# A change to a kernel

A Trainium2 kernel in raw Bass. Each change is traced through the code before it is run; then its result is given, and at the end why.

## The kernel

This version passes the check below. Parts that the changes do not touch are left out, as marked.

~~~python
from contextlib import ExitStack
import numpy as np
import concourse.bass as bass
from concourse import mybir
F32 = mybir.dt.float32
F32R = mybir.dt.float32r
BF16 = mybir.dt.bfloat16
F16 = mybir.dt.float16
ALU = mybir.AluOpType
ACT = mybir.ActivationFunctionType
AX = mybir.AxisListType.X
P = 128
B, T, D = 2, 512, 512
H, G, HD = 32, 8, 16
REP = H // G
KT = D // P
TT = T // P
FF = (1792, 1376)
FT = tuple(-(-f // P) for f in FF)
QUADS = H // 4
SLOTS = 2 * QUADS
JOBS = 10
PHASES = ((0, 0), (0, 1), (1, 0), (1, 1))
HALF = D // 2
VW = HD + 1
QROWS = 6 * HD
MROWS = QROWS + 3
Q_PARTS = (0, 0, 1, 0, 1, 2)
K_PARTS = (0, 1, 0, 2, 1, 0)
SCALE = 1.0 / HD ** 0.5
EPS = 1e-5
LOWEST = -3.0e38
LAST_JOB = (3, 7, 9)
def score_blocks(i):
    if i < 4:
        return ((i, 3, 0),)
    if i < 8:
        return ((i - 4, 2, 0), (i - 4, 0, 3 * P))
    return ((2 * i - 16, 1, 0), (2 * i - 15, 1, 2 * P))
def trans_blocks(i):
    if i < 4:
        return ((i, 0, 0),)
    if i < 8:
        return ((i - 4, 1, 0), (i - 4, 3, 3 * P))
    return ((2 * i - 16, 2, 0), (2 * i - 15, 2, 2 * P))
PV_BLOCKS = (tuple((j, 0, j, 0) for j in range(4)),
             tuple((j, 1, 4 + j, 0) for j in range(4)) + tuple((j, 3, 4 + j, 3 * P) for j in range(4)),
             tuple((j, 2, 8 + j // 2, j % 2 * 2 * P) for j in range(4)))
def pv_of_job(j):
    return j // JOBS, sum(j % JOBS > last for last in LAST_JOB)
RAW, SPLIT, HSPLIT, PRING, SRING = 2, 3, 3, 11, 3
TWICE_IN_A_ROW = (("k", 0, 0), ("v", 0, 0))
def chunk_table():
    names = []
    for l in range(2):
        names += [("q", l, m) for m in range(4)]
        names += [("k", l, m) for m in range(1 if l == 0 else 4)]
        names += [("v", l, m) for m in range(1 if l == 0 else 4)]
        for f in range(FT[l]):
            names += [("g", l, f), ("u", l, f)]
        names += [("o", l, nh, c) for nh in range(2) for c in range(2)]
        names += [("d", l, nh, c) for nh in range(2) for c in range(-(-FT[l] // 2))]
    return {n: i for i, n in enumerate(names)}
PE_US = {"xtr": 0.45, "ctr": 0.45, "proj": 2.6, "v0": 5.1, "v1": 2.62, "out": 1.31, "S": 0.22,
         "Mt": 0.1, "T": 0.22, "PV": 0.95, "otr": 0.45}
ACT_US = {"whi": 0.52, "root": 1.5, "root2": 1.5, "xhi": 0.6, "chi": 0.48, "qhi": 0.48,
          "qmid": 0.52, "tanh": 0.48, "exp": 0.5, "oev": 0.5, "hhi": 0.52}
DVE_US = {"stats": 3.0, "rstd": 1.7, "rstd2": 1.2, "xn": 0.34, "xlo": 0.66, "clo": 0.6, "qres": 0.6,
          "vsum": 0.6, "gsum": 0.6, "hmul": 0.6, "xadd": 0.6, "smax": 0.7, "mrow": 0.15,
          "norm": 0.75, "hlo": 0.65}
POOL_US = {"msplit": 1.4, "wlo": 1.25, "qlo": 1.2, "xbias": 1.25, "mask": 0.42}
SP_US = {"wload": 0.45, "losave": 0.45, "loback": 0.45, "qkout": 0.45, "qkin": 2.7, "mout": 0.45, "min": 0.45, "store": 0.45, "bo1": 0.45}
US = {"pe": PE_US, "act": ACT_US, "dve": DVE_US, "pool": POOL_US, "sp": SP_US}
SIGNAL = {"pe": 0.18, "act": 0.16, "dve": 0.24, "pool": 0.16, "sp": 0.1}
TRANSFER = 2.0
EARLY = 4.0
LATE = 3.0
LOAD_AHEAD = 17.0
LEAD_JOBS = 0
HEADS = (10, 0, 0, 7)
CTX_AT = 3
QK_AT = 0
S_AT, S_SPAN = 0.0, 0.7
MT_AT = 0.75
T_AT, T_SPAN = 0.1, 0.8
PV_AT = (0.55, 0.95, 1.1)
OTR_AT = 1.2
LN_EVERY = 2
LN_SLOTS = (9, 9, 10, 10)
V_SLOTS = (11, 13)
NEAR = 0.05
X_LOADED = (4.0, 7.0)
NEVER = 1e9
def plan():
    line = {e: [] for e in US}
    saved = {}
    busy = {e: [] for e in US}
    table = chunk_table()
    state = {"t": 0.0, "chunk": 0, "g": 0, "acc": 0, "ring": 0, "qk": 0, "hs": 0, "tj": 0, "gate": 0}
    end = {}
    def gap(engine, ready, cost):
        lane = busy[engine]
        i = len(lane)
        while i and lane[i - 1][1] > ready:
            i -= 1
        while i < len(lane) and lane[i][0] < ready + cost:
            ready = max(ready, lane[i][1])
            i += 1
        return ready
    def place(engine, ready, *step):
        cost = US[engine][step[0]]
        start = gap(engine, max(ready, 0.0), cost)
        busy[engine].append((start, start + cost))
        busy[engine].sort()
        line[engine].append((start, len(line[engine]), step))
        return start + cost + SIGNAL[engine]
    def pe_step(ready, *step):
        start = max(state["t"], ready)
        line["pe"].append((start, len(line["pe"]), step))
        state["t"] = start + PE_US[step[0]]
        return state["t"] + SIGNAL["pe"]
    def take(name):
        state[name] += 1
        return state[name] - 1
    def at(*name):
        return end.get(name if len(name) > 1 else name[0], NEVER)
    def after(*name):
        return end.get(name if len(name) > 1 else name[0], 0.0)
    def freed(ring, n, depth):
        return at(ring, n - depth) if n >= depth else 0.0
    def chunk_ready(again):
        c = state["chunk"]
        load = max(after("raw", c - RAW), state["t"] - LOAD_AHEAD)
        whi = gap("act", max(load + TRANSFER, after("used", c - SPLIT)), ACT_US["whi"])
        if again:
            return max(whi + ACT_US["whi"] + SIGNAL["act"], after("used", c - SPLIT) + SP_US["loback"] + TRANSFER)
        return gap("pool", whi + ACT_US["whi"] + SIGNAL["act"], POOL_US["wlo"]) + POOL_US["wlo"] + SIGNAL["pool"]
    def chunk(name):
        c, at = take("chunk"), table[name]
        load = place("sp", max(after("raw", c - RAW), state["t"] - LOAD_AHEAD), "wload", c, at)
        whi = place("act", max(load + TRANSFER, after("used", c - SPLIT)), "whi", c)
        if at in saved:
# ... lines 143 to 152 left out
    def ln_stats(l, b):
        ready = after("x_final", l - 1, b) if l else X_LOADED[b]
        stats = place("dve", max(ready, after("ln_scratch")), "stats", l, b)
        done = end["stats", l, b, "x"] = place("dve", place("act", stats, "root", l, b), "rstd", l, b)
        if l == 0:
            done = end["stats", l, b, "n"] = place("dve", place("act", done, "root2", l, b), "rstd2", l, b)
        end["ln_scratch"] = done
    def ln_tile(l, b, kind, slot, tt):
        g = take("g")
        xn = place("dve", max(at("stats", l, b, kind), after("xtr")), "xn", l, b, kind, tt, g)
        e = end["xtr"] = pe_step(max(xn, after("g", g - 2)), "xtr", g, l, b, kind, tt)
        hi = place("act", max(e, after("x_read", slot)), "xhi", g, kind, slot, tt)
        end["g", g] = end["x", slot] = place("dve", hi, "xlo", g, kind, slot, tt)
    def xn_ready(l, b, kind):
        ready = max(at("stats", l, b, kind), after("xtr"))
        return ready if ready == NEVER else gap("dve", ready, DVE_US["xn"]) + DVE_US["xn"] + SIGNAL["dve"]
    def ctx_tile(ph, slot, kt):
        g = take("g")
        e = pe_step(max(after("norm"), after("g", g - 2)), "ctr", g, kt)
        if kt == KT - 1:
            end["ctr", ph] = e
        hi = place("act", max(e, after("x_read", slot)), "chi", g, slot, kt)
        end["g", g] = end["x", slot] = place("dve", hi, "clo", g, slot, kt)
    def proj_ready(xslot, *name):
        return max(after("g", state["g"] - 2), at("x", xslot), chunk_ready(table[name] in saved))
    def proj(name, xslot, m):
        g, c = take("g"), chunk(name)
        e = pe_step(max(after("g", g - 2), at("x", xslot), end["split", c]), "proj", c, g, xslot, m)
        end["used", c] = end["x_read", xslot] = e
        return g, e
# ... lines 183 to 196 left out
    def qk_ready(kind, l, m, xslot, octet):
        last = 2 * octet - 3
        if kind == "k" and l:
            last = {8: 7, 9: 15}.get(octet, last)
        if (kind == "q" and octet >= 2 or kind == "k" and l) and at("T", last) == NEVER:
            return NEVER
        return proj_ready(xslot, kind, l, m)
# ... lines 204 to 221 left out
    def v_ready(l, xslot, part):
        a = state["acc"]
        again = table[("v", l, part * (1 + l))] in saved
        return max(freed("acc", a, 2), freed("acc", a + 1, 2), at("x", xslot), chunk_ready(again))
    def ffn_job(l, xslot, f, which):
        m = min(P, FF[l] - f * P)
        g, e = proj((which, l, f), xslot, m)
        if which == "g":
            n = take("gate")
            done = place("act", max(e, after("gate", n - 2)), "tanh", n, g, m)
            end["g", g] = end["gsum", n] = place("dve", done, "gsum", n, g, m)
        else:
            n = state["gate"] - 1
            free = max(e, end["gsum", n], after("h_used"))
            end["g", g] = end["gate", n] = end["h"] = place("dve", free, "hmul", n, g, f, m)
    def out_ready(l, slot, nh, kind, tile, i, first):
        r = max(freed("acc", state["acc"], 2), freed("acc", state["acc"] + 1, 2)) if first else 0.0
        r = max(r, at("x", slot) if kind == "o" else after("h"))
        if i == 0:
            r = max(r, chunk_ready(table[(kind, l, nh, tile // 2)] in saved))
        if kind == "d":
            hi = gap("act", max(end["h"], after("h_slot", state["hs"] - HSPLIT)), ACT_US["hhi"])
            r = max(r, gap("dve", hi + ACT_US["hhi"] + SIGNAL["act"], DVE_US["hlo"]) + DVE_US["hlo"] + SIGNAL["dve"])
        return r
    def out_tile(l, b, slot, nh, kind, tile, i, first, last, chunk_done):
        ready, rows, h = 0.0, P, -1
        if first:
# ... lines 249 to 254 left out
        ready = max(ready, end["split", w], at("x", slot) if kind == "o" else 0.0)
# ... lines 256 to 284 left out
    def score_ready(u, i):
        if u >= 2 and at("msplit", u - 2) == NEVER:
            return NEVER
        return max(after("ring", state["ring"] - SRING), at("q", u // 2),
                   at("k", u // 2 if u >= 2 * QUADS else 0), at("k", 4) if u < 2 * QUADS else 0.0)
    def score(u, i):
        r = take("ring")
        operands = max(at("q", u // 2), at("k", u // 2 if u >= 2 * QUADS else 0))
        e = pe_step(max(after("ring", r - SRING), operands), "S", r, u, i)
        end["ring", r] = place("dve", max(e, after("msplit", u - 2)), "smax", r, u, i)
        if i == JOBS - 1:
            end["msplit", u] = place("pool", max(end["ring", r], after("Mt", u - 2)), "msplit", u)
    def mtrans_ready(u):
        return max(after("ring", state["ring"] - SRING), at("msplit", u))
    def mtrans(u):
        r = take("ring")
        e = end["Mt", u] = pe_step(max(after("ring", r - SRING), end["msplit", u]), "Mt", r, u)
        done = end["ring", r] = place("dve", max(e, after("mout", u - 2)), "mrow", r, u)
        done = end["mout", u] = place("sp", max(done, after("min", u - 2)), "mout", u) + TRANSFER
        end["min", u] = place("sp", max(done, after("T", u - 4)), "min", u) + TRANSFER
    def p_freed(j):
        return at("PV", *pv_of_job(j - PRING)) if j >= PRING else 0.0
    def trans_ready(u, i):
        return max(after("ring", state["ring"] - SRING), at("min", u), p_freed(state["tj"]) - 0.4)
    def trans(u, i):
        r, j = take("ring"), take("tj")
        e = end["T", u] = pe_step(max(after("ring", r - SRING), at("min", u)), "T", r, j, u, i)
        if i < JOBS - 1:
            end["T", u] = NEVER
        done = end["ring", r] = place("act", max(e, p_freed(j)), "exp", r, j, i)
        end["p", j] = place("pool", done, "mask", j, i)
    def pv_ready(u, s):
        v = max(at("v", 0, 0), at("v", 0, 1)) if u < 2 * QUADS else at("v", *PHASES[u // QUADS])
        return max(v, at("p", JOBS * u + LAST_JOB[s]), at("oev", u - 1) if u else 0.0)
    def pv(u, s):
        e = end["PV", u, s] = pe_step(pv_ready(u, s), "PV", u, s)
        if s == 2:
            end["oev", u] = place("act", max(e, after("otr", u - 1)), "oev", u)
    def otr_ready(u):
        first = after("ctr", u // QUADS - 1) if u % QUADS == 0 and u >= QUADS else 0.0
        if u % QUADS == 0 and u >= QUADS and at("ctr", u // QUADS - 1) == NEVER:
            return NEVER
        return max(at("oev", u), after("g", state["g"] - 2), first)
    def otr(u):
        g = take("g")
        e = end["otr", u] = pe_step(max(at("oev", u), after("g", g - 2)), "otr", g, u)
        end["g", g] = end["norm"] = end["norm", u] = place("dve", e, "norm", u, g)
    def w_ln(l, b, kind, slot, stats):
        w = [(0.1, lambda: at("x_final", l - 1, b) if l else 0.0, lambda: ln_stats(l, b))] if stats else []
        return w + [(0.5, lambda: max(xn_ready(l, b, kind), after("g", state["g"] - 2)),
                     lambda tt=tt: ln_tile(l, b, kind, slot, tt)) for tt in range(TT)]
    def w_v(l, b, xslot):
        return [(2.6 if l == 0 else 5.2, lambda part=part: NEVER if (l, b) == (1, 1) and at("PV", 2 * QUADS - 1, 2) == NEVER
                 else v_ready(l, xslot, part), lambda part=part: v_job(l, b, xslot, part)) for part in range(1 + l)]
    def w_qk(kind, l, b, m, xslot, octet):
        return [(2.6, lambda: qk_ready(kind, l, m, xslot, octet), lambda: qk_job(kind, l, b, m, xslot, octet))]
    def w_octet(ph, o, xslot):
        l, b = PHASES[ph]
        return [w for kind in ("qk" if l else "q") for w in w_qk(kind, l, b, o, xslot, 4 * ph + o)]
    def w_ffn(l, xslot):
        return [(2.6, lambda f=f, w=w: proj_ready(xslot, w, l, f), lambda f=f, w=w: ffn_job(l, xslot, f, w))
                for f in range(FT[l]) for w in "gu"]
    def w_ctx(ph, slot):
        return [(0.9, lambda: max(at("norm", QUADS * ph + QUADS - 1), after("g", state["g"] - 2)),
                 lambda kt=kt: ctx_tile(ph, slot, kt)) for kt in range(KT)]
# ... lines 350 to 362 left out
                w[HEADS[ph] + CTX_AT:HEADS[ph] + CTX_AT] = w_ctx(ph, slot)
            halves += w
        return halves
    ln_1, ln_n = w_ln(0, 1, "x", 1, True), w_ln(0, 0, "n", 1, False)
    q, k0, k1 = w_octet(0, 0, 0), w_qk("k", 0, 0, 0, 0, 0), w_qk("k", 0, 1, 0, 1, 4)
    prologue = (w_ln(0, 0, "x", 0, True) + ln_1[:1] + q + ln_1[1:3] + k0 + ln_1[3:] + k1
                + w_v(0, 1, 1) + ln_n[:1] + w_v(0, 0, 0) + ln_n[1:])
    ffn00 = w_ffn(0, 1)
    fill = list(prologue)
    starts = [sum(c for c, _, _ in fill)]
    starts += [starts[0] + 1.3 * LEAD_JOBS]
    head, ffn00 = ffn00[:LEAD_JOBS], ffn00[LEAD_JOBS:]
    fill += head
    starts.append(sum(c for c, _, _ in fill))
    def out_then_ln(w, ln):
        cut = len(w) - 4 * LN_EVERY
        out = w[:cut]
        for i in range(4):
            out += w[cut + i * LN_EVERY:cut + (i + 1) * LN_EVERY] + ln[i:i + 1]
        return out
# ... lines 383 to 398 left out
        for slot, w in zip(V_SLOTS, w_v(1, ph - 1, ph - 1)):
# ... lines 400 to 436 left out
        can = fill[0][1]() if fill else NEVER
# ... lines 438 to 460 left out
    return {e: [s for _, _, s in sorted(x, key=lambda x: x[:2])] for e, x in line.items()}
def numbered(steps, *kinds):
    out = {}
    for s in steps:
        if s[0] in kinds:
            out[s] = len(out) + 1
    return out
def by(numbers, *at):
    return {tuple(s[i] for i in at) if len(at) > 1 else s[at[0]]: n for s, n in numbers.items()}
def two_layers(nc, x_in, weights, qk_bias, ln_w, bv, bo0, bo1, qk_scratch, m_scratch, lo_scratch, out):
    steps = plan()
    PE, SE, VE, GP, SP = (steps[e] for e in ("pe", "act", "dve", "pool", "sp"))
# ... lines 473 to 480 left out
    def kept_before(c):
        mine = [n for old, n in kept.items() if old < c and old % SPLIT == c % SPLIT]
        return max(mine) if mine else None
    n_g_made, n_acc_made, n_chunk_used, n_out_used, count = {}, {}, {}, {}, 0
# ... lines 485 to 494 left out
        elif s[0] in ("v1", "out"):
# ... lines 496 to 525 left out
    n_xbias_l0 = max(n_xbias[s[1]] for s in GP if s[0] == "xbias" and s[2] == 0)
    n_tanh = by(numbered(SE, "tanh"), 1)
    n_xhi = by(numbered(SE, "xhi", "chi"), 1)
    n_hhi = by(numbered(SE, "hhi"), 1)
    n_hlo = by(numbered(VE, "hlo"), 1)
    n_xn = by(numbered(VE, "xn"), 5)
    n_stats = by(numbered(VE, "stats", "rstd", "rstd2"), 0, 1, 2)
    n_root = by(numbered(SE, "root", "root2"), 0, 1, 2)
    arrival, qk_read, seen = {}, {}, {}
    for s in SP:
# ... lines 536 to 547 left out
    with ExitStack() as ctx:
        def sb(name, shape, dt):
            return ctx.enter_context(nc.sbuf_tensor(name, shape, dt))
        def sem(name):
            return ctx.enter_context(nc.semaphore(name))
# ... lines 553 to 562 left out
        k_op = sb("k_op", [MROWS, 2, 8, T], BF16)
# ... lines 564 to 569 left out
        xn = sb("xn", [P, D], F32)
        gate = sb("gate", [P, 2, T], F32)
        causal = sb("causal", [P, 512], BF16)
        ident = sb("ident", [P, P], F32)
        ident16 = sb("ident16", [P, P], BF16)
# ... lines 575 to 584 left out
        mv = sb("mv", [P, B, TT, 2], F32)
        ve = sb("ve", [P, TT], F32)
        ms = sb("ms", [P, TT], F32)
        root = sb("root", [P, TT], F32)
        root2 = sb("root2", [P, TT], F32)
        newton = sb("newton", [P, TT], F32)
        rstd = sb("rstd", [P, B, TT], F32)
        rstd_n = sb("rstd_n", [P, B, TT], F32)
        s_ring = [ctx.enter_context(nc.psum_tensor(f"s_ring{i}", [P, 512], F32)) for i in range(SRING)]
        g_ring = [ctx.enter_context(nc.psum_tensor(f"g_ring{i}", [P, 512], F32)) for i in range(2)]
        acc = [ctx.enter_context(nc.psum_tensor(f"acc{i}", [P, 512], F32)) for i in range(2)]
        pv_ps = ctx.enter_context(nc.psum_tensor("pv_ps", [P, 512], F32))
# ... lines 597 to 602 left out
        consts_made = sem("consts_made")
        ones_made = sem("ones_made")
# ... lines 605 to 608 left out
        msplit_done = sem("msplit_done")
        qhi_done, qmid_done, qlo_done = sem("qhi_done"), sem("qmid_done"), sem("qlo_done")
        tanh_done, xhi_done = sem("tanh_done"), sem("xhi_done")
        hhi_done, hlo_done = sem("hhi_done"), sem("hlo_done")
        xn_done, stats_done, root_done = sem("xn_done"), sem("stats_done"), sem("root_done")
        dve_chain, pool_chain = sem("dve_chain"), sem("pool_chain")
        qk_out = [sem(f"qk_out{i}") for i in range(2)]
        q_here = [sem(f"q_here{i}") for i in range(2)]
        k_here = [sem(f"k_here{i}") for i in range(2)]
        m_out = [sem(f"m_out{i}") for i in range(2)]
        m_here = [sem(f"m_here{i}") for i in range(2)]
        xbias_done = sem("xbias_done")
        stored = sem("stored")
        block = ctx.enter_context(nc.Block())
        hmul_of_gate = {s[1]: g_free[s] for s in VE if s[0] == "hmul"}
        gsum_of_gate = {s[1]: g_free[s] for s in VE if s[0] == "gsum"}
        qk_g = {s[1]: s[2] for s in SE if s[0] == "qhi"}
        xtr_made = {n_xn[s[1]]: n_g_made[s[1]] for s in PE if s[0] == "xtr"}
        x_final = {}
        for s in VE:
            if s[0] == "xadd":
                x_final[(s[2], s[3])] = max(n_xbias[s[1]], x_final.get((s[2], s[3]), 0))
# ... lines 631 to 633 left out
        rest_before, before = {}, None
# ... lines 635 to 668 left out
        def k_slot_and_head(u, j):
            head = 4 * (u % QUADS) + j
            if u < 2 * QUADS:
                return u // QUADS, head // REP
            return u // 2 % 2, head % 8
        def v_head(u, j):
            l, b = PHASES[u // QUADS]
            head = 4 * (u % QUADS) + j
            if l == 1:
                return b, head
            from_batch, group = head // REP % 2, b * (G // 2) + head // (2 * REP)
            return 1, G * from_batch + group
        first_loads = [s for s in SP if s[0] == "wload" and s[1] < RAW]
        @block.sync
        def _(sp):
            def load_weights(s):
                _, c, at = s
                if c >= RAW:
                    if c - RAW in n_split:
                        sp.wait_ge(split_done, n_split[c - RAW])
                    else:
                        sp.wait_ge(whi_done, n_whi[c - RAW])
                sp.dma_start(w_raw[:, c % RAW, :], weights[at]).then_inc(raw_here[c % RAW], 16)
# ... lines 692 to 703 left out
            for s in SP:
# ... lines 705 to 713 left out
                elif kind == "loback":
                    _, c, at, first = s
                    sp.wait_ge(work_done, n_chunk_used[c - SPLIT])
                    sp.wait_ge(lo_kept[first % SPLIT], kept[first])
                    if kept_before(c) is not None:
                        sp.wait_ge(lo_kept[c % SPLIT], kept_before(c))
                    sp.dma_start(w_lo[:, c % SPLIT, :].bitcast(F32), lo_scratch[at]
                                 ).then_inc(lo_back[c % SPLIT], 16)
                elif kind == "qkout":
                    n = s[1]
                    sp.wait_ge(qlo_done, n_qlo[n])
                    if n >= 2:
                        for what, slot, count in qk_read[n - 2]:
                            sp.wait_ge((q_here if what == "q" else k_here)[slot], count)
                    sp.dma_start(qk_scratch[n % 2], qk_parts[:, n % 2, :, :]).then_inc(qk_out[n % 2], 16)
                elif kind == "qkin":
# ... lines 730 to 775 left out
        def _(pool):
            chain = [0]
            def link(ins):
                chain[0] += 1
                ins.then_inc(pool_chain, 1)
                pool.wait_ge(pool_chain, chain[0])
            link(pool.memset(ident[:, :], 0.0))
            pool.affine_select(out=ident[:, :], in_=ident[:, :], compare_op=ALU.not_equal, fill=1.0,
                               base=0, pattern=[[-1, P]], channel_multiplier=1).then_inc(consts_made, 1)
            link(pool.memset(ident16[:, :], 0.0))
            pool.affine_select(out=ident16[:, :], in_=ident16[:, :], compare_op=ALU.not_equal, fill=1.0,
                               base=0, pattern=[[-1, P]], channel_multiplier=1).then_inc(consts_made, 1)
            link(pool.memset(causal[:, :], 0.0))
            pool.affine_select(out=causal[:, 512 - P:], in_=causal[:, 512 - P:], compare_op=ALU.is_ge,
                               fill=LOWEST, base=0, pattern=[[-1, P]], channel_multiplier=1
                               ).then_inc(consts_made, 1)
            for s in GP:
                kind = s[0]
                if kind == "wlo":
                    c = s[1]
                    pool.wait_ge(whi_done, n_whi[c])
                    if kept_before(c) is not None:
                        pool.wait_ge(lo_kept[c % SPLIT], kept_before(c))
                    pool.tensor_tensor(w_lo[:, c % SPLIT, :], w_raw[:, c % RAW, :],
                                       w_hi[:, c % SPLIT, :].bitcast(F32), ALU.subtract
                                       ).then_inc(split_done, 1)
                elif kind == "qlo":
                    n = s[1]
                    pool.wait_ge(qmid_done, n_qmid[n])
                    pool.tensor_tensor(qk_parts[:, n % 2, 2, :], rest[:, :], qk_parts[:, n % 2, 1, :],
                                      ALU.subtract).then_inc(qlo_done, 1)
                elif kind == "msplit":
                    u = s[1]
# ... lines 809 to 820 left out
                elif kind == "xbias":
# ... lines 822 to 826 left out
                    bias = bo_all[:, nh * HALF:(nh + 1) * HALF].unsqueeze(1).to_broadcast([P, 2, HALF])
                    pool.tensor_tensor(dst, dst, bias, ALU.add).then_inc(xbias_done, 1)
                else:
                    _, j, i = s
# ... lines 831 to 842 left out
        def _(act):
            for s in SE:
# ... lines 845 to 864 left out
                elif kind == "tanh":
                    _, n, g, m = s
                    act.wait_ge(work_done, n_g_made[g])
                    if n >= 2:
                        act.wait_ge(g_freed, hmul_of_gate[n - 2])
                    act.activation(gate[0:m, n % 2, :], g_ring[g % 2][0:m, :], ACT.Tanh, scale=0.5
                                   ).then_inc(tanh_done, 1)
                elif kind in ("xhi", "chi"):
                    g = s[1]
                    act.wait_ge(work_done, n_g_made[g])
                    if x_last_read[g] is not None:
                        act.wait_ge(work_done, x_last_read[g])
# ... lines 877 to 880 left out
                    else:
# ... lines 882 to 885 left out
                        if what == "x":
                            act.activation(dst, ps, ACT.Copy).then_inc(xhi_done, 1)
                        else:
                            for kt in range(KT):
# ... lines 890 to 892 left out
                elif kind == "qhi":
                    _, n, g, what, l, m = s
                    act.wait_ge(work_done, n_g_made[g])
                    if n >= 2:
                        act.wait_ge(qk_out[n % 2], 16 * (n // 2))
                    if n == 0:
                        act.wait_ge(consts_here, 48)
                    act.activation(qk_parts[:, n % 2, 0, :], g_ring[g % 2][:, :], ACT.Identity,
                                   bias=biases[:, l, "qk".index(what), m:m + 1]).then_inc(qhi_done, 1)
                elif kind == "qmid":
                    n = s[1]
# ... lines 904 to 912 left out
                elif kind == "root":
                    _, l, b = s
                    act.wait_ge(stats_done, n_stats[("stats", l, b)])
                    act.activation(root[:, :], ve[:, :], ACT.Sqrt).then_inc(root_done, 1)
                elif kind == "root2":
                    _, l, b = s
                    act.wait_ge(stats_done, n_stats[("rstd", l, b)])
                    act.activation(root2[:, :], ms[:, :], ACT.Sqrt).then_inc(root_done, 1)
                else:
                    raise AssertionError(kind)
        @block.vector
        def _(dve):
            chain = [0]
            def link(ins):
                chain[0] += 1
                ins.then_inc(dve_chain, 1)
                dve.wait_ge(dve_chain, chain[0])
                return chain[0]
            def inverse_root(dst, value, rooted):
                link(dve.reciprocal(dst, rooted))
                link(dve.tensor_tensor(newton[:, :], dst, dst, ALU.mult))
                link(dve.tensor_tensor(newton[:, :], newton[:, :], value, ALU.mult))
                link(dve.tensor_scalar(newton[:, :], newton[:, :], -0.5, 1.5, ALU.mult, ALU.add))
                return dve.tensor_tensor(dst, dst, newton[:, :], ALU.mult)
            dve.memset(k_op[QROWS:MROWS, :, :, :], 1.0)
            dve.memset(pv_ps[:, :], 0.0)
            dve.memset(v_op[:, :, :, :, HD:VW].rearrange("p s t h c -> p (s t h) c"), 1.0
                       ).then_inc(ones_made, 1)
            for s in VE:
                kind = s[0]
                if kind == "stats":
                    _, l, b = s
                    if l == 1:
                        dve.wait_ge(xbias_done, x_final[(0, b)])
                    for tt in range(TT):
                        if l == 0:
# ... lines 949 to 953 left out
                    link(last)
                    dve.tensor_scalar(ve[:, :], mv[:, b, :, 1], EPS, None, ALU.add).then_inc(stats_done, 1)
                elif kind == "rstd":
                    _, l, b = s
                    dve.wait_ge(root_done, n_root[("root", l, b)])
                    if l == 1:
                        inverse_root(rstd[:, b, :], ve[:, :], root[:, :]).then_inc(stats_done, 1)
                    else:
                        link(inverse_root(rstd[:, b, :], ve[:, :], root[:, :]))
                        link(dve.tensor_tensor(ms[:, :], rstd[:, b, :], rstd[:, b, :], ALU.mult))
                        link(dve.tensor_tensor(ms[:, :], ms[:, :], mv[:, b, :, 1], ALU.mult))
                        dve.tensor_scalar(ms[:, :], ms[:, :], EPS, None, ALU.add).then_inc(stats_done, 1)
                elif kind == "rstd2":
                    _, l, b = s
                    dve.wait_ge(root_done, n_root[("root2", l, b)])
                    link(inverse_root(rstd_n[:, b, :], ms[:, :], root2[:, :]))
                    dve.tensor_tensor(rstd_n[:, b, :], rstd_n[:, b, :], rstd[:, b, :], ALU.mult
                                      ).then_inc(stats_done, 1)
                elif kind == "xn":
                    _, l, b, what, tt, g = s
                    n = n_xn[g]
                    dve.wait_ge(stats_done, n_stats[("rstd2" if what == "n" else "rstd", l, b)])
                    if n >= 2:
                        dve.wait_ge(work_done, xtr_made[n - 1])
                    scale = rstd if what == "x" else rstd_n
                    dve.tensor_scalar(xn[:, :], x[:, b * TT + tt, :], mv[:, b, tt, 0:1],
                                      scale[:, b, tt:tt + 1], ALU.subtract, ALU.mult).then_inc(xn_done, 1)
                elif kind in ("xlo", "clo"):
                    g = s[1]
                    dve.wait_ge(xhi_done, n_xhi[g])
# ... lines 984 to 988 left out
                    else:
# ... lines 990 to 994 left out
                        if what == "x":
                            dve.tensor_tensor(lo, ps, hi, ALU.subtract).then_inc(g_freed, 1)
                        else:
                            for kt in range(KT):
# ... lines 999 to 1002 left out
                elif kind == "qres":
# ... lines 1004 to 1009 left out
                    dve.scalar_tensor_tensor(
                        out=rest[:, :], in0=g_ring[g % 2][:, :],
                        scalar=biases[:, l, "qk".index(what), m:m + 1], in1=qk_parts[:, n % 2, 0, :],
                        op0=ALU.add, op1=ALU.subtract).then_inc(g_freed, 1)
                elif kind == "vsum":
                    _, a, l, b, part, i = s
# ... lines 1016 to 1031 left out
                elif kind == "gsum":
                    _, n, g, m = s
                    dve.wait_ge(tanh_done, n_tanh[n])
                    dve.scalar_tensor_tensor(
                        out=gate[0:m, n % 2, :], in0=gate[0:m, n % 2, :], scalar=1.0,
                        in1=g_ring[g % 2][0:m, :], op0=ALU.add, op1=ALU.mult).then_inc(g_freed, 1)
                elif kind == "hmul":
                    _, n, g, f, m = s
                    dve.wait_ge(g_freed, gsum_of_gate[n])
                    dve.wait_ge(work_done, n_g_made[g])
                    if f_before[s] is not None:
                        dve.wait_ge(*f_before[s])
                    dve.scalar_tensor_tensor(
                        out=h[0:m, f, :], in0=gate[0:m, n % 2, :], scalar=0.5,
                        in1=g_ring[g % 2][0:m, :], op0=ALU.mult, op1=ALU.mult).then_inc(g_freed, 1)
                elif kind == "hlo":
                    _, hs, f, rows = s
# ... lines 1049 to 1052 left out
                elif kind == "xadd":
# ... lines 1054 to 1057 left out
                    dve.tensor_tensor(dst, acc[a % 2][:, :].rearrange("p (t n) -> p t n", t=2), dst,
                                      ALU.add).then_inc(acc_freed, 1)
                elif kind == "smax":
                    _, r, u, i = s
                    dve.wait_ge(ring_made, n_ring[r])
                    if i == 0 and u == 0:
                        dve.wait_ge(consts_made, 3)
                    if i == 0 and u >= 2:
                        dve.wait_ge(msplit_done, n_msplit[u - 2])
# ... lines 1067 to 1080 left out
                elif kind == "norm":
# ... lines 1082 to 1088 left out
                    dve.tensor_tensor(
                        context[:, :, c0:c0 + 4 * HD].rearrange("p q (j d) -> p q j d", j=4),
                        sums[:, :, :, 0:HD], recip[:, :, :].unsqueeze(3).to_broadcast([P, TT, 4, HD]),
                        ALU.mult).then_inc(g_freed, 1)
                else:
                    raise AssertionError(kind)
        @block.tensor
        def _(pe):
            def three_passes(dst, w, xa, first, last, skip=False):
                for i, (a, c) in enumerate(((0, 0), (0, 1), (1, 0))):
                    ins = pe.matmul(dst, w[a], xa[c], start=first and i == 0, stop=last and i == 2,
                                    skip_group_check=skip)
                return ins
            def wait_g(g):
                if g >= 2:
                    pe.wait_ge(g_freed, n_g_free[g - 2])
            def wait_ring(r):
                if r >= SRING:
                    old = ring_step[r - SRING]
                    if old[0] == "T":
                        pe.wait_ge(exp_done, exp_of_ring[r - SRING])
                    else:
                        pe.wait_ge(smax_done, n_smax[r - SRING])
            def wait_acc(a):
                if a >= 2:
                    pe.wait_ge(acc_freed, n_acc_free[a - 2])
            def wait_chunk(c):
                if c in n_split:
                    pe.wait_ge(split_done, n_split[c])
                else:
                    pe.wait_ge(whi_done, n_whi[c])
                    pe.wait_ge(lo_back[c % SPLIT], backs[c])
            pe.wait_ge(consts_made, 2)
            for s in PE:
                kind = s[0]
                if kind == "xtr":
                    _, g, l, b, what, tt = s
                    wait_g(g)
                    pe.wait_ge(xn_done, n_xn[g])
                    for kt in range(KT):
                        last = pe.transpose(g_ring[g % 2][:, kt * P:(kt + 1) * P],
                                            xn[:, kt * P:(kt + 1) * P], ident[:, :])
                    last.then_inc(work_done, 1)
                elif kind == "ctr":
                    _, g, kt = s
# ... lines 1134 to 1215 left out
                elif kind == "T":
                    _, r, j_no, u, i = s
                    wait_ring(r)
                    if u == 0 and i == 0:
                        pe.wait_ge(ones_made, 1)
                    if i == 0:
                        pe.wait_ge(m_here[u % 2], 16 * (u // 2 + 1))
                    for j, kt, at in trans_blocks(i):
# ... lines 1224 to 1230 left out
                elif kind == "PV":
                    _, u, n_step = s
                    l, b = PHASES[u // QUADS]
                    if n_step == 0:
                        if u % QUADS == 0:
                            pe.wait_ge(acc_freed, max(v_made[(0, 0)], v_made[(0, 1)]) if l == 0 else v_made[(1, b)])
                        if u:
                            pe.wait_ge(oev_done, n_oev[u - 1])
# ... lines 1239 to 1255 left out
def chunks_of(w, cols, tiles):
    k, n = w.shape
    rows = -(-k // (P * tiles)) * P * tiles
    wide = -(-n // cols) * cols
    full = np.zeros((rows, wide), w.dtype)
    full[:k, :n] = w
    c = full.reshape(rows // (P * tiles), tiles, P, wide // cols, cols)
    return c.transpose(3, 0, 2, 1, 4).reshape(-1, P, 512)
# ... lines 1264 to 1275 left out
        both = np.stack([chunks_of(gate, P, KT), chunks_of(up, P, KT)], axis=1)
# ... lines 1277 to 1279 left out
def kernel(**inputs):
# ... lines 1281 to 1296 left out
    args = [nc.dram_tensor(f"{n}_in", a.shape, F32, kind="ExternalInput").ap() for n, a in arrays.items()]
    qk_scratch = nc.dram_tensor("qk_scratch", (2, P, 3, T), BF16).ap()
    m_scratch = nc.dram_tensor("m_scratch", (2, 48, P), BF16).ap()
    lo_scratch = nc.dram_tensor("lo_scratch", arrays["weights"].shape, F32).ap()
    out = nc.dram_tensor("y_out", (B, T, D), F32, kind="ExternalOutput").ap()
# ... lines 1302 to 1305 left out
~~~

## The check

Each version is built for the chip and then run in the instruction-level simulator with its race detector on. The run must end, and the outputs must be finite and agree with the reference within bounds. A version can fail by a data race, a semaphore race, a deadlock, NaN or inf, wrong values, a read of memory that it has not written, or a refusal by the build. The simulator fills memory that was never written with NaN and refuses most reads of bytes that still belong to an earlier tile.

## Change 1, to the kernel above

~~~diff
--- before.py
+++ after.py
@@ -30,6 +30,7 @@
 SCALE = 1.0 / HD ** 0.5
 EPS = 1e-5
 LOWEST = -3.0e38
+TWO_ONES = 1.0 + 127.0 / 2 ** 16
 LAST_JOB = (3, 7, 9)
 def score_blocks(i):
     if i < 4:
@@ -65,17 +66,17 @@
          "Mt": 0.1, "T": 0.22, "PV": 0.95, "otr": 0.45}
 ACT_US = {"whi": 0.52, "root": 1.5, "root2": 1.5, "xhi": 0.6, "chi": 0.48, "qhi": 0.48,
           "qmid": 0.52, "tanh": 0.48, "exp": 0.5, "oev": 0.5, "hhi": 0.52}
-DVE_US = {"stats": 3.0, "rstd": 1.7, "rstd2": 1.2, "xn": 0.34, "xlo": 0.66, "clo": 0.6, "qres": 0.6,
+DVE_US = {"stats": 3.0, "rstd": 1.1, "rstd2": 1.2, "xn": 0.34, "xlo": 0.66, "clo": 0.6, "qres": 0.6,
           "vsum": 0.6, "gsum": 0.6, "hmul": 0.6, "xadd": 0.6, "smax": 0.7, "mrow": 0.15,
-          "norm": 0.75, "hlo": 0.65}
-POOL_US = {"msplit": 1.4, "wlo": 1.25, "qlo": 1.2, "xbias": 1.25, "mask": 0.42}
+          "norm": 0.75, "hlo": 0.65, "ms": 0.6}
+POOL_US = {"msplit": 1.4, "wlo": 1.25, "qlo": 1.2, "xbias": 1.25, "mask": 0.42, "xn": 0.9}
 SP_US = {"wload": 0.45, "losave": 0.45, "loback": 0.45, "qkout": 0.45, "qkin": 2.7, "mout": 0.45, "min": 0.45, "store": 0.45, "bo1": 0.45}
 US = {"pe": PE_US, "act": ACT_US, "dve": DVE_US, "pool": POOL_US, "sp": SP_US}
 SIGNAL = {"pe": 0.18, "act": 0.16, "dve": 0.24, "pool": 0.16, "sp": 0.1}
 TRANSFER = 2.0
 EARLY = 4.0
 LATE = 3.0
-LOAD_AHEAD = 17.0
+LOAD_AHEAD = 40.0
 LEAD_JOBS = 0
 HEADS = (10, 0, 0, 7)
 CTX_AT = 3
@@ -90,6 +91,7 @@
 V_SLOTS = (11, 13)
 NEAR = 0.05
 X_LOADED = (4.0, 7.0)
+WARM = 22
 NEVER = 1e9
 def plan():
     line = {e: [] for e in US}
@@ -154,16 +156,25 @@
         ready = after("x_final", l - 1, b) if l else X_LOADED[b]
         stats = place("dve", max(ready, after("ln_scratch")), "stats", l, b)
         done = end["stats", l, b, "x"] = place("dve", place("act", stats, "root", l, b), "rstd", l, b)
-        if l == 0:
-            done = end["stats", l, b, "n"] = place("dve", place("act", done, "root2", l, b), "rstd2", l, b)
         end["ln_scratch"] = done
-    def ln_tile(l, b, kind, slot, tt):
+    def ln_rms(b):
+        done = place("dve", after("ln_scratch"), "ms", 0, b)
+        done = end["stats", 0, b, "n"] = place("dve", place("act", done, "root2", 0, b), "rstd2", 0, b)
+        end["ln_scratch"] = done
+    def ln_tile(l, b, kind, slot, tt, own=None):
         g = take("g")
-        xn = place("dve", max(at("stats", l, b, kind), after("xtr")), "xn", l, b, kind, tt, g)
+        if own is not None:
+            engine = "dve" if own == 0 else "pool"
+            xn = place(engine, at("stats", l, b, kind), "xn", l, b, kind, tt, g, own)
+        else:
+            xn = place("dve", max(at("stats", l, b, kind), after("xtr")), "xn", l, b, kind, tt, g, -1)
         e = end["xtr"] = pe_step(max(xn, after("g", g - 2)), "xtr", g, l, b, kind, tt)
         hi = place("act", max(e, after("x_read", slot)), "xhi", g, kind, slot, tt)
         end["g", g] = end["x", slot] = place("dve", hi, "xlo", g, kind, slot, tt)
-    def xn_ready(l, b, kind):
+    def xn_ready(l, b, kind, own=None):
+        if own is not None:
+            ready = at("stats", l, b, kind)
+            return ready if ready == NEVER else gap("pool", ready, POOL_US["xn"]) + POOL_US["xn"] + SIGNAL["pool"]
         ready = max(at("stats", l, b, kind), after("xtr"))
         return ready if ready == NEVER else gap("dve", ready, DVE_US["xn"]) + DVE_US["xn"] + SIGNAL["dve"]
     def ctx_tile(ph, slot, kt):
@@ -329,6 +340,10 @@
         g = take("g")
         e = end["otr", u] = pe_step(max(at("oev", u), after("g", g - 2)), "otr", g, u)
         end["g", g] = end["norm"] = end["norm", u] = place("dve", e, "norm", u, g)
+    def w_early_ln(b, kind, slot, first):
+        w = [(0.1, lambda: 0.0, lambda: ln_stats(0, b) if kind == "x" else ln_rms(b))]
+        return w + [(0.5, lambda tt=tt: max(xn_ready(0, b, kind, first + tt), after("g", state["g"] - 2)),
+                     lambda tt=tt: ln_tile(0, b, kind, slot, tt, first + tt)) for tt in range(TT)]
     def w_ln(l, b, kind, slot, stats):
         w = [(0.1, lambda: at("x_final", l - 1, b) if l else 0.0, lambda: ln_stats(l, b))] if stats else []
         return w + [(0.5, lambda: max(xn_ready(l, b, kind), after("g", state["g"] - 2)),
@@ -363,10 +378,10 @@
                 w[HEADS[ph] + CTX_AT:HEADS[ph] + CTX_AT] = w_ctx(ph, slot)
             halves += w
         return halves
-    ln_1, ln_n = w_ln(0, 1, "x", 1, True), w_ln(0, 0, "n", 1, False)
+    ln_0, ln_1, ln_n = w_early_ln(0, "x", 0, 0), w_early_ln(1, "x", 1, TT), w_early_ln(0, "n", 1, 2 * TT)
     q, k0, k1 = w_octet(0, 0, 0), w_qk("k", 0, 0, 0, 0, 0), w_qk("k", 0, 1, 0, 1, 4)
-    prologue = (w_ln(0, 0, "x", 0, True) + ln_1[:1] + q + ln_1[1:3] + k0 + ln_1[3:] + k1
-                + w_v(0, 1, 1) + ln_n[:1] + w_v(0, 0, 0) + ln_n[1:])
+    rms_1 = [(0.1, lambda: 0.0, lambda: ln_rms(1))]
+    prologue = (ln_0 + ln_1[:1] + q + k0 + w_v(0, 0, 0) + ln_1[1:] + k1 + ln_n[:1] + w_v(0, 1, 1) + ln_n[1:] + rms_1)
     ffn00 = w_ffn(0, 1)
     fill = list(prologue)
     starts = [sum(c for c, _, _ in fill)]
@@ -528,8 +543,8 @@
     n_xhi = by(numbered(SE, "xhi", "chi"), 1)
     n_hhi = by(numbered(SE, "hhi"), 1)
     n_hlo = by(numbered(VE, "hlo"), 1)
-    n_xn = by(numbered(VE, "xn"), 5)
-    n_stats = by(numbered(VE, "stats", "rstd", "rstd2"), 0, 1, 2)
+    n_xn, n_xn_pool = by(numbered(VE, "xn"), 5), by(numbered(GP, "xn"), 5)
+    n_stats = by(numbered(VE, "stats", "rstd", "ms", "rstd2"), 0, 1, 2)
     n_root = by(numbered(SE, "root", "root2"), 0, 1, 2)
     arrival, qk_read, seen = {}, {}, {}
     for s in SP:
@@ -611,6 +626,7 @@
         tanh_done, xhi_done = sem("tanh_done"), sem("xhi_done")
         hhi_done, hlo_done = sem("hhi_done"), sem("hlo_done")
         xn_done, stats_done, root_done = sem("xn_done"), sem("stats_done"), sem("root_done")
+        xn_pool_done, rows_made = sem("xn_pool_done"), sem("rows_made")
         dve_chain, pool_chain = sem("dve_chain"), sem("pool_chain")
         qk_out = [sem(f"qk_out{i}") for i in range(2)]
         q_here = [sem(f"q_here{i}") for i in range(2)]
@@ -623,7 +639,8 @@
         hmul_of_gate = {s[1]: g_free[s] for s in VE if s[0] == "hmul"}
         gsum_of_gate = {s[1]: g_free[s] for s in VE if s[0] == "gsum"}
         qk_g = {s[1]: s[2] for s in SE if s[0] == "qhi"}
-        xtr_made = {n_xn[s[1]]: n_g_made[s[1]] for s in PE if s[0] == "xtr"}
+        xtr_made = {n_xn[s[1]]: n_g_made[s[1]] for s in PE if s[0] == "xtr" and s[1] in n_xn}
+        own_xn = {s[5]: s[6] for s in VE + GP if s[0] == "xn"}
         x_final = {}
         for s in VE:
             if s[0] == "xadd":
@@ -789,6 +806,8 @@
             pool.affine_select(out=causal[:, 512 - P:], in_=causal[:, 512 - P:], compare_op=ALU.is_ge,
                                fill=LOWEST, base=0, pattern=[[-1, P]], channel_multiplier=1
                                ).then_inc(consts_made, 1)
+            pool.memset(k_op[QROWS:MROWS, :, :, :].rearrange("c s h t -> c (s h t)").bitcast(F32), TWO_ONES
+                        ).then_inc(rows_made, 1)
             for s in GP:
                 kind = s[0]
                 if kind == "wlo":
@@ -799,6 +818,12 @@
                     pool.tensor_tensor(w_lo[:, c % SPLIT, :], w_raw[:, c % RAW, :],
                                        w_hi[:, c % SPLIT, :].bitcast(F32), ALU.subtract
                                        ).then_inc(split_done, 1)
+                elif kind == "xn":
+                    _, l, b, what, tt, g, own = s
+                    pool.wait_ge(stats_done, n_stats[("rstd2" if what == "n" else "rstd", l, b)])
+                    scale = rstd if what == "x" else rstd_n
+                    pool.tensor_scalar(h[:, own, :], x[:, b * TT + tt, :], mv[:, b, tt, 0:1],
+                                       scale[:, b, tt:tt + 1], ALU.subtract, ALU.mult).then_inc(xn_pool_done, 1)
                 elif kind == "qlo":
                     n = s[1]
                     pool.wait_ge(qmid_done, n_qmid[n])
@@ -916,7 +941,7 @@
                     act.activation(root[:, :], ve[:, :], ACT.Sqrt).then_inc(root_done, 1)
                 elif kind == "root2":
                     _, l, b = s
-                    act.wait_ge(stats_done, n_stats[("rstd", l, b)])
+                    act.wait_ge(stats_done, n_stats[("ms", l, b)])
                     act.activation(root2[:, :], ms[:, :], ACT.Sqrt).then_inc(root_done, 1)
                 else:
                     raise AssertionError(kind)
@@ -934,7 +959,6 @@
                 link(dve.tensor_tensor(newton[:, :], newton[:, :], value, ALU.mult))
                 link(dve.tensor_scalar(newton[:, :], newton[:, :], -0.5, 1.5, ALU.mult, ALU.add))
                 return dve.tensor_tensor(dst, dst, newton[:, :], ALU.mult)
-            dve.memset(k_op[QROWS:MROWS, :, :, :], 1.0)
             dve.memset(pv_ps[:, :], 0.0)
             dve.memset(v_op[:, :, :, :, HD:VW].rearrange("p s t h c -> p (s t h) c"), 1.0
                        ).then_inc(ones_made, 1)
@@ -956,13 +980,13 @@
                 elif kind == "rstd":
                     _, l, b = s
                     dve.wait_ge(root_done, n_root[("root", l, b)])
-                    if l == 1:
-                        inverse_root(rstd[:, b, :], ve[:, :], root[:, :]).then_inc(stats_done, 1)
-                    else:
-                        link(inverse_root(rstd[:, b, :], ve[:, :], root[:, :]))
-                        link(dve.tensor_tensor(ms[:, :], rstd[:, b, :], rstd[:, b, :], ALU.mult))
-                        link(dve.tensor_tensor(ms[:, :], ms[:, :], mv[:, b, :, 1], ALU.mult))
-                        dve.tensor_scalar(ms[:, :], ms[:, :], EPS, None, ALU.add).then_inc(stats_done, 1)
+                    inverse_root(rstd[:, b, :], ve[:, :], root[:, :]).then_inc(stats_done, 1)
+                elif kind == "ms":
+                    _, l, b = s
+                    dve.wait_ge(stats_done, n_stats[("rstd", l, b)])
+                    link(dve.tensor_tensor(ms[:, :], rstd[:, b, :], rstd[:, b, :], ALU.mult))
+                    link(dve.tensor_tensor(ms[:, :], ms[:, :], mv[:, b, :, 1], ALU.mult))
+                    dve.tensor_scalar(ms[:, :], ms[:, :], EPS, None, ALU.add).then_inc(stats_done, 1)
                 elif kind == "rstd2":
                     _, l, b = s
                     dve.wait_ge(root_done, n_root[("root2", l, b)])
@@ -970,13 +994,14 @@
                     dve.tensor_tensor(rstd_n[:, b, :], rstd_n[:, b, :], rstd[:, b, :], ALU.mult
                                       ).then_inc(stats_done, 1)
                 elif kind == "xn":
-                    _, l, b, what, tt, g = s
+                    _, l, b, what, tt, g, own = s
                     n = n_xn[g]
                     dve.wait_ge(stats_done, n_stats[("rstd2" if what == "n" else "rstd", l, b)])
-                    if n >= 2:
+                    if own < 0 and n >= 2:
                         dve.wait_ge(work_done, xtr_made[n - 1])
                     scale = rstd if what == "x" else rstd_n
-                    dve.tensor_scalar(xn[:, :], x[:, b * TT + tt, :], mv[:, b, tt, 0:1],
+                    dst = xn[:, :] if own < 0 else h[:, own, :]
+                    dve.tensor_scalar(dst, x[:, b * TT + tt, :], mv[:, b, tt, 0:1],
                                       scale[:, b, tt:tt + 1], ALU.subtract, ALU.mult).then_inc(xn_done, 1)
                 elif kind in ("xlo", "clo"):
                     g = s[1]
@@ -1118,16 +1143,23 @@
                 else:
                     pe.wait_ge(whi_done, n_whi[c])
                     pe.wait_ge(lo_back[c % SPLIT], backs[c])
-            pe.wait_ge(consts_made, 2)
+            pe.wait_ge(consts_made, 3)
+            for _ in range(WARM):
+                pe.matmul(s_ring[SRING - 1][:, :], ident16[:, :], causal[:, :], start=True, stop=True)
             for s in PE:
                 kind = s[0]
                 if kind == "xtr":
                     _, g, l, b, what, tt = s
                     wait_g(g)
-                    pe.wait_ge(xn_done, n_xn[g])
+                    own = own_xn[g]
+                    if g in n_xn_pool:
+                        pe.wait_ge(xn_pool_done, n_xn_pool[g])
+                    else:
+                        pe.wait_ge(xn_done, n_xn[g])
+                    src = xn[:, :] if own < 0 else h[:, own, :]
                     for kt in range(KT):
                         last = pe.transpose(g_ring[g % 2][:, kt * P:(kt + 1) * P],
-                                            xn[:, kt * P:(kt + 1) * P], ident[:, :])
+                                            src[:, kt * P:(kt + 1) * P], ident[:, :])
                     last.then_inc(work_done, 1)
                 elif kind == "ctr":
                     _, g, kt = s
@@ -1217,7 +1249,7 @@
                     _, r, j_no, u, i = s
                     wait_ring(r)
                     if u == 0 and i == 0:
-                        pe.wait_ge(ones_made, 1)
+                        pe.wait_ge(rows_made, 1)
                     if i == 0:
                         pe.wait_ge(m_here[u % 2], 16 * (u // 2 + 1))
                     for j, kt, at in trans_blocks(i):
@@ -1232,6 +1264,8 @@
                     _, u, n_step = s
                     l, b = PHASES[u // QUADS]
                     if n_step == 0:
+                        if u == 0:
+                            pe.wait_ge(ones_made, 1)
                         if u % QUADS == 0:
                             pe.wait_ge(acc_freed, max(v_made[(0, 0)], v_made[(0, 1)]) if l == 0 else v_made[(1, b)])
                         if u:
~~~

### Trace

1. Hunks in order.
- `TWO_ONES` constant added.
- Cost tables: `rstd` shorter, new DVE `ms`, new Pool `xn`. `LOAD_AHEAD` 40, `WARM` 22.
- `ln_stats` loses root2/rstd2. New `ln_rms` places `ms`, `root2`, `rstd2`. `ln_tile` takes `own`: 0 goes to DVE, 1 to 11 go to Pool, -1 is the old path.
- `xn_ready` gains a Pool branch. `w_early_ln` is new. The prologue is reordered and `rms_1` appended.
- `n_xn_pool`, `ms` in `n_stats`, semaphores `xn_pool_done` and `rows_made`, `xtr_made` filtered, `own_xn`.
- Pool: fp32 memset of `k_op[QROWS:MROWS]` that increments `rows_made`; `xn` into `h[:, own, :]`.
- ACT: `root2` waits on `ms`.
- DVE: `k_op` memset removed, `rstd` split from `ms`, `xn` destination chosen by `own`.
- PE: `consts_made` 3, 22 matmuls into `s_ring[2]`, `xtr` source and wait, `T` waits on `rows_made`, `PV` waits on `ones_made`.

2. Deciding lines left out: `chunk`, `qk_job`, `v_job`, `out_tile`, `w_out`, the `qkin` body, the `stats` body, the S/T/PV matmuls, `f_before`, and the declaration of `h`. No guess is made at them.

3. `TWO_ONES`. 127/2^16 is 0x3F80 units of 2^-23, since 0x3F80 = 16256 = 127·128. The bits are 0x3F803F80, two bf16 ones. Rows 96 to 98, 8192 bf16 per row, become 4096 fp32. The start partition 96 is a quadrant start, and the operand is SBUF, legal for GpSimd. The value is right.

4. Who reads the ones rows? `T` now has `pe.wait_ge(rows_made, 1)` at u = 0, i = 0, in the same position as the old `ones_made` wait that covered the DVE memset. S steps run before the first T and did not have that wait before either, so by the printed waits they do not need those rows. The moved wait closes it.

5. Waits lost with `ones_made` at T. That semaphore is attached to the `v_op` memset, which follows the `pv_ps` memset on DVE. It now stands at `PV`, u = 0, n_step = 0, before the first PE use of `pv_ps` and `v_op`. Covered by `pe.wait_ge(ones_made, 1)`.

6. Warm matmuls. `consts_made` counts `ident`, `ident16`, `causal`: 3, so both operands are written. bf16 [128,128] by [128,512] gives 512 fp32 columns, one bank. `causal` holds -3e38 in bf16, finite, and the identity picks each value once. The next writer of `s_ring[2]` is ring r = 2, another matmul. The Trainium skill, "PSUM — Partial Sum Buffer", states that matmuls start and complete in program order. The first reader, `smax` at r = 2, waits on `ring_made`. Closed.

7. Early `xn` into `h`. Slots: ln_0 uses 0 to 3, ln_1 4 to 7, ln_n 8 to 11. `h` is indexed by f up to FT[0] − 1 = 13, with T = D = 512 columns. Each slot is written once, and the PE reads it after `xn_done` (own 0) or `xn_pool_done` with the count of its g. Pool reads `rstd`, `mv` and `x` after `stats_done` reaches the `rstd` or `rstd2` count. The later `hmul` write to `h[0:m, f, :]` waits `work_done` for its own proj, which comes after all prologue `xtr` steps on the PE. That wait orders the reuse. The dtype of `h` is unprinted; `hmul` feeds an hi/lo split, which fits fp32.

8. The shared `xn` buffer. DVE n = 1 is own 0 and writes `h`. n = 2 is the first tile with own = -1 and waits `xtr_made[1]`, harmless. From n = 3 on, each waits on the previous transpose of `xn`. The filter keeps the Pool g values out of the dictionary.

9. `stats_done` order on DVE. The prologue gives stats(0,0)=1, rstd(0,0)=2, stats(0,1)=3, rstd(0,1)=4, ms(0,0)=5, rstd2(0,0)=6, ms(0,1)=7, rstd2(0,1)=8. Each placement starts after `ln_scratch`, so the order holds. `root_done`: root(0,0)=1, root(0,1)=2, root2(0,0)=3, root2(0,1)=4.

10. Scratch between rstd(0,0) and stats(0,1). rstd(0,0) ends on `dst·newton`. `ve` and `root` are read inside linked instructions, so they are complete before stats(0,1) writes `ve`, and ACT's `root` write waits on count 3. Before the change rstd(0,b) was fully linked. Its last instruction is now unlinked and reads `newton`. The next `newton` writer is rstd(0,1), which waits `root_done` ≥ 2, after `stats_done` ≥ 3. A count of 3 includes increment 2. Ordered through the counter.

11. ms(0,0) waits `stats_done` ≥ 2 for `rstd[:, 0, :]`. It is the first writer of `ms`. rstd2(0,0) waits root2(0,0), which waited for count 5, so increment 4, the last `newton` reader, is included. rstd2(0,0) reads `ms` and `root2` within links, and its final instruction touches only `rstd_n` and `rstd`.

12. ms(0,1) overwrites `ms`. Earlier readers: ACT root2(0,0), finished before rstd2(0,0) passed `root_done` ≥ 3, and the linked `newton·value`. root2(0,1) overwrites `root2` after count 7; its reader, the linked `reciprocal`, is done. No hazard there.

13. Does the late `ms(0,1)` meet changed inputs? `mv[:, 1]` and `rstd[:, 1]` are overwritten by layer-1 stats, which wait `xbias_done` for `x_final[(0, b)]` and are placed behind `ln_scratch`, on DVE after the links of `ms`. Pool's reads of `mv[:, 0]`, `rstd_n` and `x` precede their `xtr`, which precedes the out projection, `xadd` and `xbias`. The chain runs through `xn_pool_done`, `work_done` and `xbias_done`.

14. Reordered prologue, x slot 1. ln_1 tiles write it, k1 and v(0,1) read it, ln_n then rewrites it behind `x_last_read[g]`. v(0,0) reads slot 0, already made by ln_0. The chunk order is now q, k, v, k, v. k(0,0) and v(0,0) are each used twice, but not consecutively, against the name `TWICE_IN_A_ROW`. The old order was k0 then k1, and v(0,1) then v(0,0), both in a row. What the table switches sits in the omitted part of `chunk`. The printed `loback` path waits `lo_kept[first % SPLIT]` for the save and `work_done` on `n_chunk_used[c - SPLIT]`; for the second k, c = 3, that key is chunk 0 (q), which exists. If the table only suppresses the save, both uses reload and split afresh, correct in any order.

15. Deadlock. Pool `xn` waits on DVE counts placed earlier in plan time, and `xtr` follows it. `wload` with `LOAD_AHEAD` 40 is still placed after `raw` of c − 2, matching its wait on `split_done` or `whi_done`. `xn_ready` for own 0 uses Pool's lane, which shifts only an estimate. No cycle appears in the printed waits.

16. Weighing. No printed line gives a certain fault. The open points are unprinted: the `TWICE_IN_A_ROW` handling and the dtype of `h`. The riskiest new access is the reuse of `h` slots 0 to 11 as normalised input, closed by the PE's `xn_done` (own 0) or `xn_pool_done` wait before the transpose and by `hmul`'s `dve.wait_ge(work_done, n_g_made[g])`. A pass is expected, with a race the likeliest alternative.

Verdict before the run: it passes the check (chance of passing: 66 in 100).

### Result

The version failed with a data race.

~~~text
RaceCondition: Serialization hazard (Pool instruction with Q7 core 6 writing SBUF partitions 96-111 then Pool instruction with Q7 core 0 writing SBUF partitions 96-111): the earlier instruction is Pool instruction #11 and engine Pool is only synchronized with Pool instructions through #10 when the current instruction issues; two Q7 cores both reading, or both writing, the same 16 SBUF partitions at the same time can corrupt data and hang the Pool engine (seen on trn2 hardware). Make the Pool engine wait for the earlier instruction's completion before it issues the current one.
Earlier instruction:
I-1583 :  PL TensorScalarAffineSelect out=[dt.bfloat16@causal_set+384:[[512, 128], [1, 128]]] in=[R[Pool_val_-10374682_1584], dt.bfloat16@causal_set+384:[[512, 128], [1, 128]]] base=0 pattern=[[-1, 128]] channel_multiplier=1 compare_op=AluOpType.is_ge fill_value=nan  update:S[consts_made]++1
Current instruction:
I-1586 :  PL Memset out=[dt.float32@k_op_set+393216:[[4096, 3], [1, 4096]]] mode=Const constant=1065369472  update:S[rows_made]++1
~~~

## Trying a fix

The message names two Pool writers of SBUF partitions 96-111. The earlier is the `causal` `affine_select`: its operand starts at partition 0, so core 6 owns 96-111. The current one is the memset of `k_op[QROWS:MROWS]`, added by the change. QROWS = 6 * 16 = 96, so it starts at 96 and core 0 writes there. The last wait is `link` on the `causal` memset, which leaves the select, Pool instruction #11, uncovered. Different addresses do not help, because the hazard lies in two cores using the same partitions. The same slip stands behind the memset: the next step from `GP` can use core 6 while core 0 still writes. A repair that leaves the memset in its place on Pool must supply completion on both sides: `consts_made` reaches 3 only after all three selects, and `rows_made` reaches 1 after the memset.

~~~diff
--- before.py
+++ after.py
@@ -807,6 +807,8 @@
                                fill=LOWEST, base=0, pattern=[[-1, P]], channel_multiplier=1
                                ).then_inc(consts_made, 1)
+            pool.wait_ge(consts_made, 3)
             pool.memset(k_op[QROWS:MROWS, :, :, :].rearrange("c s h t -> c (s h t)").bitcast(F32), TWO_ONES
                         ).then_inc(rows_made, 1)
+            pool.wait_ge(rows_made, 1)
             for s in GP:
                 kind = s[0]
~~~

The first wait orders the select before the memset, and the second orders the memset before every step of `GP`. Both semaphores are raised by Pool instructions already issued, so neither wait can deadlock, and no count changes for the PE. The remaining risk is a second fault that this early stop hid: the reuse of `h`, the reordered prologue with its saved chunks, or the split `stats` chain. The printed waits cover those, so a pass is likelier. Chance of passing: 82 in 100.

The patched version passed the check.

The run confirms that with the two waits the reported race is gone and that no other fault shows; a chip was not run. The wait on `consts_made` stands between the two reported instructions. The wait on `rows_made` covers a pair that the message does not report, and it was not tested alone. Pool gives up overlap among its cores on both sides of the memset. Returning the fill to DVE, as before the change, would remove both pairs. The forecast's "The printed waits cover those" guesses at the saved chunks, whose handling in `chunk` is left out.

## Why change 1 failed

The deciding rule comes from the message: two different Q7 cores must not both write, or both read, the same 16 partitions at once, even in different tensors. The message gives partitions 96-111 to core 0 for the memset that starts at partition 96, so the cores are counted from the operand's start partition. The Trainium skill, "GPSIMD Engine Reference", says consecutive Pool instructions are no barrier between cores.

In the passing kernel the first two unlinked selects were followed by full-height memsets from partition 0, so each partition kept its core.

The trace in hindsight. Step 3 closed the new memset with "The start partition 96 is a quadrant start, and the operand is SBUF, legal for GpSimd." Its arithmetic is right, but it checked only value and legality. Step 4 then looked only at the PE readers. No step compared the memset with the Pool instructions on either side of it.

The printed code showed both ingredients: the preceding `affine_select` ends in `.then_inc(consts_made, 1)` with no Pool wait after it, and the memset starts at `QROWS` while the constants before it start at partition 0.

Step 16's "No printed line gives a certain fault" is therefore false. Step 10's "Before the change rstd(0,b) was fully linked" is also inexact, without bearing on this fault: the old branch linked `inverse_root` and the two products, but its last `dve.tensor_scalar(ms[:, :], ...)` only incremented `stats_done`. The lines behind its open points, `TWICE_IN_A_ROW` and the dtype of `h`, are unchanged in the patched version.

To carry over. When a compute instruction is added or moved to GpSimd, compare the start partitions of its operands with those of the Pool instructions before and after it that no wait separates from it. Where different cores would both read, or both write, the same 16 partitions, Pool must wait for the earlier instruction's completion before it issues the later one, even if the two use different tensors.
